# Folding the window sums through W2 every four steps instead of every two, with a full-width W2/b2 stationary operand and a diagonal degree matrix

A Trainium2 kernel in raw Bass, reviewed for correctness before it was run.

## The reference

~~~python
import numpy as np
import jax
import jax.numpy as jnp
def _softmax(x, axis=-1):
    return jax.nn.softmax(x, axis=axis)
def _gelu(x):
    return jax.nn.gelu(x, approximate=True)
def _silu(x):
    return jax.nn.silu(x)
def _sigmoid(x):
    return jax.nn.sigmoid(x)
def _layernorm(x, axis=-1, eps=1e-05):
    m = jnp.mean(x, axis=axis, keepdims=True)
    v = jnp.var(x, axis=axis, keepdims=True)
    return (x - m) / jnp.sqrt(v + eps)
def _scatter_add(tgt, idx, src, axis=0):
    return tgt.at[idx].add(src)
def _segment_sum(src, seg, n):
    return jax.ops.segment_sum(src, seg, n)
kernel_name = 'mk_gnn_preln_d1_gnn_r8_d8cb73'
def setup_inputs(seed: int=0):
    np.random.seed(seed)
    _w = jnp.asarray
    def _rec_inputs():
        import jax
        import jax.numpy as jnp
        _gk = jax.random.key(seed)
        x = -0.0001006 + 1 * jax.random.normal(jax.random.fold_in(_gk, 1), (12500, 48), jnp.float32)
        src = jax.random.randint(jax.random.fold_in(_gk, 2), (400000,), 0, 12500, jnp.int32)
        dst = jnp.minimum((12500 * jax.random.uniform(jax.random.fold_in(_gk, 3), (400000,)) ** 2.0).astype(jnp.int32), 99999)
        _o = jnp.argsort(dst, stable=True)
        src = src[_o]
        dst = dst[_o]
        edge_attr_32 = 0.000189758 + 1.00013 * jax.random.normal(jax.random.fold_in(_gk, 11), (400000, 32), jnp.float32)
        return (x, src, dst, edge_attr_32)
    x, src, dst, edge_attr_32 = _rec_inputs()
    def _L0_gnn_setup():
        import jax, jax.numpy as jnp
        import numpy as np
        N_NODES = 12500
        key = jax.random.key(seed)
        k1, k2, k3, k4, k5, k6 = jax.random.split(key, 6)
        node_dim, edge_dim, hidden = (48, 32, 128)
        E = 200000
        x = jax.random.normal(k1, (N_NODES, node_dim), dtype=jnp.float32)
        edge_index = jax.random.randint(k2, (2, E), 0, N_NODES, dtype=jnp.int64)
        edge_attr = jax.random.normal(k3, (E, edge_dim), dtype=jnp.float32)
        in_dim = 2 * node_dim + edge_dim
        s1 = 1.0 / np.sqrt(in_dim)
        s2 = 1.0 / np.sqrt(hidden)
        W1 = jax.random.uniform(k4, (in_dim, hidden), minval=-s1, maxval=s1, dtype=jnp.float32)
        b1 = jax.random.uniform(k5, (hidden,), minval=-s1, maxval=s1, dtype=jnp.float32)
        W2 = jax.random.uniform(k6, (hidden, node_dim), minval=-s2, maxval=s2, dtype=jnp.float32)
        b2 = jnp.zeros((node_dim,), dtype=jnp.float32)
        return {'x': x, 'edge_index': edge_index, 'edge_attr': edge_attr, 'W1': W1, 'b1': b1, 'W2': W2, 'b2': b2}
    _L0_gnn_all = _L0_gnn_setup()
    _L0_gnn_in = {k: v for k, v in _L0_gnn_all.items() if k in ('W1', 'b1', 'W2', 'b2')}
    del _L0_gnn_all
    return {'x': x, 'src': src, 'dst': dst, 'edge_attr_32': edge_attr_32, 'L0_gnn_W1': _L0_gnn_in['W1'], 'L0_gnn_b1': _L0_gnn_in['b1'], 'L0_gnn_W2': _L0_gnn_in['W2'], 'L0_gnn_b2': _L0_gnn_in['b2']}
def reference(x, src, dst, edge_attr_32, L0_gnn_W1, L0_gnn_b1, L0_gnn_W2, L0_gnn_b2):
    import jax
    import jax.numpy as jnp
    def _L0_gnn_ref(x, edge_index, edge_attr, W1, b1, W2, b2):
        import jax, jax.numpy as jnp
        import numpy as np
        N_NODES = 12500
        src, dst = (edge_index[0], edge_index[1])
        x_i = x[dst]
        x_j = x[src]
        tmp = jnp.concatenate([x_i, x_j, edge_attr], axis=1)
        h = jax.nn.relu(tmp @ W1 + b1)
        msg = h @ W2 + b2
        out = jax.ops.segment_sum(msg, dst, num_segments=N_NODES)
        return out
    edge_index = jnp.stack([src, dst])
    h = jnp.maximum(_layernorm(x, axis=-1), 0.0)
    x = x + _L0_gnn_ref(h, edge_index, edge_attr_32, L0_gnn_W1, L0_gnn_b1, L0_gnn_W2, L0_gnn_b2)
    return x
_drawn_inputs = setup_inputs
def setup_inputs(seed=0):
    import zlib
    import numpy as np
    out = dict(_drawn_inputs(seed))
    spreads = {'L0_gnn_b2': (0.0, 0.1)}
    factors = {}
    for name, (base, spread) in spreads.items():
        noise = np.random.default_rng([zlib.crc32(name.encode()), seed]).standard_normal(out[name].shape)
        drawn = base * np.exp(spread * noise) if base else spread * noise
        out[name] = jnp.asarray(drawn.astype(out[name].dtype))
    for name, factor in factors.items():
        out[name] = (out[name] * factor).astype(out[name].dtype)
    return out
~~~

## The kernel before

This version passed the check below.

Parts that the change does not touch are left out, as marked.

~~~python
from contextlib import ExitStack
import concourse.bass as bass
from concourse import mybir
F32 = mybir.dt.float32
I32 = mybir.dt.int32
F32R = mybir.dt.float32r
ALU = mybir.AluOpType
ACT = mybir.ActivationFunctionType
AX = mybir.AxisListType
ds = bass.ds
P = 128
BANK = 512
TILES = 4
SLOTS = 4
WIN = 48
EPS = 1e-5
PAD_NODE = 64
PERIOD = 8
BLOCKS = 9
RUN_PARTS = (6, 5)
PARTS = sum(RUN_PARTS)
LOW_BITS = 12
SPLIT_BITS = 6
WORD_SHIFT = 12
FIELD_SHIFT = 24
FIELD_MARK = 1 << FIELD_SHIFT + SPLIT_BITS - 1
HT_SLOTS = 4
EARLY = 16
EARLY_A = 32
EARLY_B = 8
EARLY_C = 24
LEAD = 4
STEP_TILES = (4, 3, 3, 3)
ROUND = len(STEP_TILES)
ROUND_TILES = sum(STEP_TILES)
LEAD_TILES = LEAD // ROUND * ROUND_TILES
GATHER_TILES = PERIOD // ROUND * ROUND_TILES
CYCLE_TILES = GATHER_TILES + TILES
CYCLES = 101
EXTRA = 8
EXTRA_TILES = EXTRA // ROUND * ROUND_TILES
PAD_TILES = 4
COUNT_PIECES = 16
ALL_TILES = EARLY * TILES + LEAD_TILES + CYCLES * CYCLE_TILES - TILES + EXTRA_TILES
def gnn(nc, x_rows, x_main, x_last, x_t, src_t, src_p, dst_t, dst_n, edge_t, w1, b1, w2, b2, out_t):
# ... lines 46 to 84 left out
    a_table = nc.dram_tensor("a_table", [padded, hidden], F32).ap()
    b_table = nc.dram_tensor("b_table", [padded, hidden], F32).ap()
    dst_row = nc.dram_tensor("dst_row", [P, n_tiles], F32).ap()
    key_row = nc.dram_tensor("key_row", [P, p_cols], F32).ap()
    base_row = nc.dram_tensor("base_row", [1, groups], F32).ap()
    ctx = ExitStack()
    with ctx:
        def sb(name, shape, dt=F32):
            return ctx.enter_context(nc.sbuf_tensor(name, shape, dt))
        def sem(name):
            return ctx.enter_context(nc.semaphore(name))
# ... lines 96 to 98 left out
        dst_rel = sb("dst_rel", [P, n_tiles])
        gath = sb("gath", [P, SLOTS, TILES, hidden])
        lhs = sb("lhs", [k_rows, SLOTS, e_cols])
        rhs = sb("rhs", [k_rows, SLOTS, hidden])
        onehot = sb("onehot", [P, SLOTS, TILES, WIN])
        deg = sb("deg", [WIN, SLOTS])
        b2_deg = sb("b2_deg", [e_row + WIN, 2, feat])
        pair_ident = sb("pair_ident", [e_row + WIN, 2 * WIN])
        sums = sb("sums", [P, 2 * WIN])
        sums_p = sb("sums_p", [P, WIN])
        idx = sb("idx", [P, SLOTS, TILES], I32)
        work = sb("work", [P, node_tiles * feat])
        h_tab = sb("h_tab", [P, BLOCKS * PARTS, words], F32R)
        early_c = sb("early_c", [P, EARLY_C, feat])
        early_stat = sb("early_stat", [P, 5, early_tiles])
# ... lines 114 to 122 left out
        sq_sb = sb("sq_sb", [P, 16, feat])
        stat = sb("stat", [P, 5, chunk_tiles])
        ident_r = sb("ident_r", [P, P], F32R)
        h_t = sb("h_t", [h_rows, HT_SLOTS, 2 * P], F32R)
        w_raw = sb("w_raw", [h_rows, 2, hidden])
        w_ab = sb("w_ab", [h_rows, 2, 2, hidden], F32R)
        w2_sb = sb("w2_sb", [hidden, feat])
        b2_bc = sb("b2_bc", [P, feat])
        ident = sb("ident", [P, P])
        ones_col = sb("ones_col", [P, 1])
        iota_gen = sb("iota_gen", [P, gen_cols])
        iota_part = sb("iota_part", [P, 1])
        base_f = sb("base_f", [1, groups])
        base_i = sb("base_i", [1, groups], I32)
# ... lines 137 to 140 left out
        settled = sb("settled", [1, 1], I32)
        gen_idx = sb("gen_idx", [P, 2], I32)
        gen_dst = sb("gen_dst", [P, 2])
        gen_rel = sb("gen_rel", [P, gen_k])
        gen_off = sb("gen_off", [P, gen_k])
        gen_msg = sb("gen_msg", [P, feat])
        out_sb = nodes[0:feat, 0:n_nodes]
        half_stage = chunk_tiles * 2 * hidden
        ab_stage = nodes[:, 0:2 * half_stage].rearrange("p (b j t h) -> p b j t h", b=2, j=chunk_tiles, t=2)
        win_at = 2 * half_stage
        slot_cols = [STEP_TILES[u % ROUND] * P for u in range(SLOTS)]
        slot_at = [win_at + sum(slot_cols[0:u]) for u in range(SLOTS)]
        dst_bc = [nodes[e_row:e_row + WIN, slot_at[u]:slot_at[u] + slot_cols[u]] for u in range(SLOTS)]
# ... lines 154 to 199 left out
        gen_a = gath[:, 2, 0, :]
        gen_zt = gath[:, 3, 0, :]
        ps = ctx.enter_context(nc.psum_tensor("ps", [P, 8, BANK], F32))
        ps_ab = ps[:, 0:4, :].rearrange("p s (j w) -> p s j w", j=2)
        ps_ht = ps[0:2 * feat, 4:6, 0:2 * P]
        ps_z = ps[:, 0:2, :]
        ps_sum = ps[:, 2, 0:2 * WIN]
        ps_out = ps[0:feat, 3, 0:2 * WIN]
        ps_sum_p = ps[:, 2, 2 * WIN:3 * WIN]
        ps_out_p = ps[0:feat, 3, 2 * WIN:3 * WIN]
        ps_cov = ps[0:1, 4, 0:1]
        ps_run = ps[:, 4:6, 0:RUN_PARTS[0] * words]
        ps_p = ps[:, 6, :]
        iota_ps = ps[:, 7, 0:WIN]
        key_iota_ps = ps[:, 7, WIN:WIN + BLOCKS]
        stores = ((0, 3), (3, 7))
# ... lines 216 to 218 left out
        w_in, we_in, w2_in = sem("w_in"), sem("we_in"), sem("w2_in")
        dst_in, dst_nat_in, src_in = sem("dst_in"), sem("dst_nat_in"), sem("src_in")
        dst_float, dst_row_stored = sem("dst_float"), sem("dst_row_stored")
        tail_zero, ident_zero, ident_ready = sem("tail_zero"), sem("ident_zero"), sem("ident_ready")
        ones_ready, iota_ready, iota_copied = sem("ones_ready"), sem("iota_ready"), sem("iota_copied")
        base_step, base_ready, base_stored, base_spread = sem("base_step"), sem("base_ready"), sem("base_stored"), sem("base_spread")
        rel_ready, pair_zero, pair_ready = sem("rel_ready"), sem("pair_zero"), sem("pair_ready")
        first_ready, inside_step = sem("first_ready"), sem("inside_step")
        cov_summed, flag_ready = sem("cov_summed"), sem("flag_ready")
        settled_step, settled_ready = sem("settled_step"), sem("settled_ready")
        stat_step, var_ready, std_ready, rstd_ready = sem("stat_step"), sem("var_ready"), sem("std_ready"), sem("rstd_ready")
        h_ready, h_turned, ht_ready = sem("h_ready"), sem("h_turned"), sem("ht_ready")
        prod_ready, ab_ready = sem("prod_ready"), sem("ab_ready")
# ... lines 232 to 313 left out
        def _(sp):
# ... lines 315 to 328 left out
            sp.dma_start(key_sb[:, 0, :].bitcast(I32), src_p).then_inc(src_in, 16)
            for s in range(SLOTS):
                sp.dma_start(rhs[e_row:k_rows, s, :], w1[2 * feat:2 * feat + edge_feat, :]).then_inc(we_in, 16)
            sp.dma_start(rhs_p[0:feat, :], w1[feat:2 * feat, :]).then_inc(we_in, 16)
            sp.dma_start(rhs_p[feat:e_row, :], w1[2 * feat:2 * feat + edge_feat // 2, :]).then_inc(we_in, 16)
            sp.dma_start(rhs_p[e_row + WIN:P, :], w1[2 * feat + edge_feat // 2:2 * feat + edge_feat, :]).then_inc(we_in, 16)
            sp.dma_start(w2_sb[:], w2).then_inc(w2_in, 16)
            sp.dma_start(b2_bc[:], b2.partition_broadcast(P)).then_inc(w2_in, 16)
            def load_edges(k, it, first):
                s, u = it * PERIOD + k, k % SLOTS
                if not first:
                    sp.wait_ge(z_ready, s - SLOTS + 1)
                cols = step_tiles(k) * P
                sp.dma_start(dst_bc[u], dst_flat[:, ds(tile_of(k, it) * P, cols)].partition_broadcast(WIN)
                             ).then_inc(dst_loaded[u], 16)
                sp.dma_start(lhs[e_row:k_rows, u, 0:cols], edge_t[:, ds(tile_of(k, it) * P, cols)]).then_inc(loaded[u], 16)
            def load_key(c, it, first=False):
                n = c + it
                if not first:
                    sp.wait_ge(p_hot_ready, TILES * n)
                sp.dma_start(p_key, key_flat[:, ds(n * e_cols, e_cols)].partition_broadcast(P)).then_inc(p_key_in, 16)
            for c in range(chunks):
                if c == 2:
                    sp.wait_ge(base_ready, 1)
                    sp.dma_start(base_row, base_f[:]).then_inc(base_stored, 16)
                if c == 3:
                    sp.wait_ge(base_stored, 16)
                    sp.dma_start(base_bc, base_row.partition_broadcast(P)).then_inc(base_spread, 16)
                    sp.wait_ge(dst_float, 1)
                    sp.dma_start(dst_row, dst_nat).then_inc(dst_row_stored, 16)
# ... lines 359 to 522 left out
        def _(act):
# ... lines 524 to 573 left out
            act.wait_ge(iota_ready, 4)
            nc.scalar.copy(iota_ps, iota_gen[:, 0:WIN]).then_inc(iota_copied, 1)
            nc.scalar.copy(key_iota_ps, key_iota[:]).then_inc(iota_copied, 1)
            act.wait_ge(w2_in, 32)
            for k in range(len(stores)):
                act.wait_ge(b_stored[k][0], 16 * ((chunks + 1) // 2))
                act.wait_ge(b_stored[k][1], 16 * (chunks // 2))
                act.wait_ge(a_stored[k][0], 16 * ((chunks + 1) // 2))
                act.wait_ge(a_stored[k][1], 16 * (chunks // 2))
            act.wait_ge(rel_ready, kinds)
            act.wait_ge(first_ready, 1)
            def take_idx(k, it):
                s, u, n = it * PERIOD + k, k % SLOTS, step_tiles(k)
                act.wait_ge(summed, s - SLOTS + 1)
                nc.scalar.copy(idx[:, u, 0:n], src_sb[:, ds(tile_of(k, it), n)]).then_inc(idx_ready, 1)
            def weigh_b2(k, it):
                s, u = it * PERIOD + k, k % SLOTS
                act.wait_ge(hott_ready, s + 1)
                if k >= 4:
                    act.wait_ge(folded, it * (PERIOD // 2) + k // 2 - 1)
                act.sem_inc(waited)
                r = e_row * (k % 2)
                nc.scalar.activation(b2_deg[r:r + WIN, k // 2 % 2, :], b2_bc[0:WIN, :], ACT.Copy, scale=deg[:, u:u + 1]
                                     ).then_inc(b2_ready, 1)
            def rectify(k, it):
                s, u = it * PERIOD + k, k % SLOTS
                act.wait_ge(z_added, s + 1)
                z = gath[:, u, 0:step_tiles(k), :]
                nc.scalar.activation(z, z, ACT.Relu).then_inc(r_ready, 1)
            def copy_sums(k, it):
                act.wait_ge(summed, it * PERIOD + k + 1)
                nc.scalar.copy(sums[:], ps_sum).then_inc(sums_copied, 1)
            def copy_sums_tail(place):
                act.wait_ge(p_summed, place + 1)
                nc.scalar.copy(sums_p[:], ps_sum_p).then_inc(p_copied, 1)
            def pick(r, c, it):
                n, t, q = c + it, r // 2, r % 2
                act.wait_ge(p_run_done, n * runs + r + 1)
                act.wait_ge(p_mask_ready, n + 1)
                if q == 0 and (t >= 2 or c):
                    act.wait_ge(p_h_ready, n * TILES + t - 1)
                act.sem_inc(waited)
                for j in range(RUN_PARTS[q]):
                    at_j = RUN_PARTS[0] * q + j
                    m = nc.scalar.activation(p_sel[:, t % 2, :, at_j], ps_run[:, q, j * words:(j + 1) * words], ACT.Copy,
                                             scale=p_mask[:, at_j, t:t + 1])
                m.then_inc(p_picked, 1)
            def keep_tail_h(place):
                act.wait_ge(p_dst_hot_t, place + 1)
                act.wait_ge(p_turned, place + 1)
                nc.scalar.copy(p_lhs[0:feat, :], ps_p[0:feat, :]).then_inc(p_lhs_ready, 1)
            def keep_early(c, it):
                if c:
                    act.wait_ge(p_turned, place_e(c - 1, it) + 1)
                else:
                    act.wait_ge(early_ready, 3)
                nc.scalar.copy(early_now[:], early_h[:, ds(it * TILES + c * TILES, TILES), :]).then_inc(early_kept, 1)
            def rectify_tail(place, first=False):
                if not first:
                    act.wait_ge(p_folded, place)
                act.sem_inc(waited)
                nc.scalar.activation(p_b2_deg[e_row:e_row + WIN, :], b2_bc[e_row:e_row + WIN, :], ACT.Copy,
                                     scale=p_deg[e_row:e_row + WIN, :]).then_inc(p_b2_ready, 1)
                act.wait_ge(p_z_ready, place + 1)
                nc.scalar.activation(p_r, ps_p.rearrange("p (t h) -> p t h", t=TILES), ACT.Relu).then_inc(p_r_ready, 1)
            def cycle(c, it, first=False, final=False):
                for j in range(PERIOD + EXTRA if final else PERIOD):
# ... lines 641 to 644 left out
                        weigh_b2(k - 3, it)
                        rectify(k - 3, it)
                    if j == 0 and not first:
                        pick(runs - 1, c - 1, it)
                    if j > 0 and not final:
                        pick(j - 1, c, it)
                    if j % 2 == 0:
                        copy_sums(k - 3, it)
                    if j == 0 and c > 1:
                        copy_sums_tail(place_p(c - 2, it))
                    if j == 4 and 0 < c <= EARLY:
                        copy_sums_tail(place_e(c - 1, it))
                    if j == 0 and 0 < c <= EARLY:
                        keep_tail_h(place_e(c - 1, it))
                    if j == 2 and 0 < c <= EARLY:
                        rectify_tail(place_e(c - 1, it), c == 1)
                    if j == 4 and not first:
                        keep_tail_h(place_p(c - 1, it))
# ... lines 663 to 680 left out
            act.wait_ge(early_ready, 2)
            act.dma_start(out_sb[:, bc_at:n_nodes], x_t[:, bc_at:n_nodes]).then_inc(xt_in, 16)
            cycle(0, 0, first=True)
            cycle(1, 0)
# ... lines 685 to 688 left out
            with act.Fori(0, cycles - 3 - EARLY) as it:
                cycle(EARLY + 2, it)
            cycle(cycles - 1, 0, final=True)
            for k in range(fetched, fetched + 3):
                weigh_b2(k - 3, 0)
                rectify(k - 3, 0)
                if k % 2 == 0:
                    copy_sums(k - 3, 0)
                if k == fetched:
                    copy_sums_tail(place_p(items - 1, 0))
            act.wait_ge(flag_ready, 1)
            outside = act.value_load(flag[0:1, 0:1], min_val=0, max_val=n_edges)
            with act.If(outside > 0):
                with act.Fori(0, true_tiles) as t:
                    act.wait_ge(g_step, 6 * t + 6)
                    nc.scalar.activation(gen_z, gen_z, ACT.Relu).then_inc(g_r, 1)
                    act.wait_ge(g_turned, t + 1)
                    nc.scalar.copy(gen_zt, ps[:, 1, 0:P]).then_inc(g_rt, 1)
            with act.Else():
                act.nop()
        @block.vector
        def _(dve):
            def stats(c, between=None, aside=None):
                xc = x_sb[:, c * chunk_tiles:(c + 1) * chunk_tiles, :]
                nc.vector.tensor_reduce(stat[:, 0, :], xc, AX.X, ALU.add).then_inc(stat_step, 1)
                if between is not None:
                    split_lo(between)
# ... lines 716 to 767 left out
            def early_stats(q):
# ... lines 769 to 774 left out
                nc.vector.scalar_tensor_tensor(
                    xc, early_stat[:, 0, part].unsqueeze(2).to_broadcast([P, count, feat]), -1.0 / feat, xc,
                    ALU.mult, ALU.add).then_inc(early_step, 1)
                dve.wait_ge(early_step, 4 * q + 2)
                nc.vector.tensor_tensor(sq, xc, xc, ALU.mult).then_inc(early_step, 1)
                dve.wait_ge(early_step, 4 * q + 3)
                nc.vector.tensor_reduce(early_stat[:, 1, part], sq, AX.X, ALU.add).then_inc(early_step, 1)
                dve.wait_ge(early_step, 4 * q + 4)
                nc.vector.tensor_scalar(early_stat[:, 2, part], early_stat[:, 1, part], 1.0 / feat, EPS, ALU.mult, ALU.add
                                        ).then_inc(early_var, 1)
            nc.vector.memset(w_raw[:], 0.0).then_inc(pads_zero, 1)
            nc.vector.memset(h_t[2 * feat:h_rows, :, :].bitcast(F32), 1.0).then_inc(pads_zero, 1)
            nc.vector.memset(lhs[0:e_row, :, :], 0.0).then_inc(ones_ready, 1)
            dve.wait_ge(x_first, 16)
            stats(0)
            write_h(0)
            dve.wait_ge(w_hi_ready, 1)
            nc.vector.tensor_tensor(w_ab[:, 1, :, :], w_raw[:], w_ab[:, 0, :, :].bitcast(F32), ALU.subtract
                                    ).then_inc(w_lo_ready, 1)
            dve.wait_ge(x_second, 16)
            def set_pair():
                nc.vector.memset(rhs[0:e_row, :, :], 0.0).then_inc(ones_ready, 1)
                nc.vector.memset(b2_deg[:], 0.0).then_inc(pair_zero, 1)
                nc.vector.memset(pair_ident[:], 0.0).then_inc(pair_zero, 1)
                dve.wait_ge(ident_ready, 1)
                dve.wait_ge(pair_zero, 2)
                nc.vector.tensor_copy(pair_ident[0:WIN, 0:WIN], ident[0:WIN, 0:WIN]).then_inc(pair_ready, 1)
                nc.vector.tensor_copy(pair_ident[e_row:e_row + WIN, WIN:2 * WIN],
                                      ident[e_row:e_row + WIN, e_row:e_row + WIN]).then_inc(pair_ready, 1)
                nc.vector.memset(h_tab[:, node_tiles:BLOCKS * PARTS, :].bitcast(F32), 0.0).then_inc(wide_zero, 1)
            stats(1, 0, set_pair)
            write_h(1)
            dve.wait_ge(x_rest, 16)
            dve.wait_ge(x_tail, 16)
            def find_bases():
                dve.wait_ge(dst_in, 16)
                for tiles, bases in zip(by_kind(dst_sb[0:1, :]), bases_by_kind(base_f[:])):
                    nc.vector.tensor_scalar(bases, tiles[..., 0], float(n_nodes - WIN), None, ALU.min).then_inc(base_step, 1)
                dve.wait_ge(base_step, kinds)
                nc.vector.tensor_copy(base_i[:], base_f[:]).then_inc(base_ready, 1)
# ... lines 815 to 817 left out
            def split_keys():
                dve.wait_ge(src_in, 32)
                src_f, part_f, key_f = key_sb[:, 0, :].bitcast(I32), key_sb[:, 1, :], key_sb[:, 2, :]
                nc.vector.tensor_scalar(part_f, src_f, 1.0 / span, 0.25 / span - 0.5, ALU.mult, ALU.add).then_inc(key_step, 1)
                dve.wait_ge(key_step, 1)
                nc.vector.tensor_scalar(part_f, part_f, float(3 << 22), None, ALU.add).then_inc(key_step, 1)
# ... lines 824 to 899 left out
            def make_hot_t(k, it):
# ... lines 901 to 903 left out
                if k >= SLOTS:
                    dve.wait_ge(z_ready, s - SLOTS + 1)
                    dve.wait_ge(b2_ready, s - SLOTS + 1)
                cols = step_tiles(k) * P
                nc.vector.tensor_scalar(lhs[0:WIN, u, 0:cols], dst_bc[u], first_node[:, ds(g, 1)], None,
                                        ALU.is_equal, ALU.add, accum_out=deg[:, u:u + 1]).then_inc(hott_ready, 1)
            def add_z(k, it):
                s, u = it * PERIOD + k, k % SLOTS
                dve.wait_ge(z_ready, s + 1)
                n = step_tiles(k)
                dve.wait_ge(gathered[u], 16 * n * fills(k, it))
                z = gath[:, u, 0:n, :].rearrange("p t h -> p (t h)")
                nc.vector.tensor_tensor(z, ps_z[:, k % 2, 0:n * P], z, ALU.add).then_inc(z_added, 1)
            def add_out(k, it, after_p=None, beside_p=None):
                bases = [dve.value_load(base_i[0:1, ds(group_of(k - 1 + h, it), 1)], min_val=0, max_val=n_nodes - WIN)
                         for h in range(2)]
                dve.wait_ge(folded, it * (PERIOD // 2) + k // 2 + 1)
                if beside_p is not None:
                    dve.wait_ge(p_folded, beside_p + 1)
                if after_p is not None:
                    dve.wait_ge(p_out_added, after_p + 1)
                for h in range(2):
                    if k > 1 or h:
                        dve.wait_ge(out_added, it * PERIOD + k - 1 + h)
                    nc.vector.tensor_tensor(out_sb[:, ds(bases[h], WIN)], ps_out[:, h * WIN:(h + 1) * WIN],
                                            out_sb[:, ds(bases[h], WIN)], ALU.add).then_inc(out_added, 1)
            def key_hot(t, c, it):
                n = c + it
                if t == 0:
                    dve.wait_ge(p_key_in, 16 * (n + 1))
                if t >= 2 or c:
# ... lines 935 to 1004 left out
            def cycle(c, it, first=False, final=False, more=True):
                for j in range(PERIOD + EXTRA if final else PERIOD):
# ... lines 1007 to 1029 left out
                        sum_picked(1, c, it)
                    if j == 7 and more:
                        key_hot(0, c + 1, it)
                    make_hot(k, it)
                    make_hot_t(k, it)
                    ends_e = 0 < c <= EARLY
                    if j % 2:
                        beside, after = None, None
                        if c > 1:
                            beside, after = {1: (place_p(c - 2, it), None), 3: (None, place_p(c - 2, it))}.get(j, (None, None))
                        if ends_e and j == 5:
                            beside = place_e(c - 1, it)
                        if ends_e and j == 7:
                            after = place_e(c - 1, it)
                        if k == 5:
                            dve.wait_ge(xt_in, 64)
                        add_out(k - 4, it, after, beside)
                    if j == 1 and c > 1:
                        add_out_tail(p_group(c - 2, it), place_p(c - 2, it), it, k - 4)
                    if j == 5 and ends_e:
                        add_out_tail(c - 1 + it, place_e(c - 1, it), it, k - 4)
                    if j == 7 and c < EARLY:
                        dst_hot_t_tail(c + it, place_e(c, it), first)
                    if j == 0 and not final:
                        part_masks(c, it)
                    if first and j == 4:
                        early_stats(4)
# ... lines 1057 to 1092 left out
                cycle(EARLY + 2, it)
            cycle(cycles - 2, 0, more=False)
            cycle(cycles - 1, 0, final=True, more=False)
            for k in range(fetched, fetched + 3):
                add_z(k - 3, 0)
                if k % 2:
                    add_out(k - 4, 0, None, place_p(items - 1, 0))
                    add_out_tail(p_group(items - 1, 0), place_p(items - 1, 0), 0, k - 4)
            add_out(fetched - 1, 0, place_p(items - 1, 0))
            dve.wait_ge(flag_ready, 1)
            outside = dve.value_load(flag[0:1, 0:1], min_val=0, max_val=n_edges)
            with dve.If(outside > 0):
                dve.wait_ge(iota_ready, 6)
                with dve.Fori(0, true_tiles) as t:
                    dve.wait_ge(g_idx_in, 32 * (t + 1))
                    nc.vector.tensor_scalar(gen_dst[:, 0:1], dst_rel[:, ds(t, 1)], 0.0, None, ALU.is_ge).then_inc(g_step, 1)
                    dve.wait_ge(g_step, 6 * t + 1)
                    nc.vector.scalar_tensor_tensor(gen_dst[:, 1:2], dst_rel[:, ds(t, 1)], float(WIN), gen_dst[:, 0:1],
# ... lines 1111 to 1115 left out
                    nc.vector.scalar_tensor_tensor(gen_dst[:, 1:2], gen_idx[:, 1:2], 1.0, gen_dst[:, 0:1],
                                                   ALU.add, ALU.mult).then_inc(g_step, 1)
                    dve.wait_ge(g_step, 6 * t + 4)
                    nc.vector.scalar_tensor_tensor(gen_rel[:], gen_dst[:, 1:2].to_broadcast([P, gen_k]), -1.0,
                                                   gen_off[:], ALU.add, ALU.subtract)
                    dve.wait_ge(g_gathered, 32 * (t + 1))
                    dve.wait_ge(g_z, t + 1)
                    nc.vector.tensor_tensor(gen_z, ps[:, 0, 0:hidden], gen_b, ALU.add).then_inc(g_step, 1)
                    dve.wait_ge(g_step, 6 * t + 5)
                    nc.vector.tensor_tensor(gen_z, gen_z, gen_a, ALU.add).then_inc(g_step, 1)
                    dve.wait_ge(g_prod, t + 1)
                    nc.vector.tensor_tensor(gen_msg[:], ps[:, 2, 0:feat], b2_bc[:], ALU.add).then_inc(g_msg, 1)
                    dve.wait_ge(g_step, 6 * t + 6)
                    dve.sem_inc(waited)
                    with dve.Fori(0, rounds) as r:
                        k = t * rounds + r
                        nc.vector.tensor_tensor(gen_oh[:], iota_gen[:].unsqueeze(1).to_broadcast([P, gen_k, gen_cols]),
                                                gen_rel[:].unsqueeze(2).to_broadcast([P, gen_k, gen_cols]),
# ... lines 1134 to 1137 left out
                        part = out_sb[:, ds(r * (gen_k * gen_cols), gen_k * gen_cols)].rearrange(
                            "p (k n) -> p k n", k=gen_k)
                        nc.vector.tensor_tensor(part, ps[0:feat, 3:3 + gen_k, 0:gen_cols], part, ALU.add).then_inc(g_acc, 1)
                        dve.wait_ge(g_acc, k + 1)
            with dve.Else():
                dve.nop()
        @block.tensor
        def _(pe):
# ... lines 1146 to 1175 left out
            pe.wait_ge(we_in, 16 * SLOTS + 48)
            pe.wait_ge(w2_in, 32)
            pe.wait_ge(ab_ready, chunks * units)
            def make_z(k, it):
# ... lines 1180 to 1183 left out
                for t in range(step_tiles(k)):
                    mm = nc.tensor.matmul(ps_z[:, k % 2, t * P:(t + 1) * P], lhs[:, u, t * P:(t + 1) * P],
                                          rhs[:, u, :], start=True, stop=True)
                mm.then_inc(z_ready, 1)
            def make_sums(k, it):
                s, u = it * PERIOD + k, k % SLOTS
                pe.wait_ge(r_ready, s + 1)
                for t in range(step_tiles(k)):
                    mm = nc.tensor.matmul(ps_sum[:, k % 2 * WIN:(k % 2 + 1) * WIN], gath[:, u, t, :], onehot[:, u, t, :],
                                          start=(t == 0), stop=(t == step_tiles(k) - 1))
                mm.then_inc(summed, 1)
            def fold(k, it):
                pe.wait_ge(sums_copied, it * (PERIOD // 2) + k // 2 + 1)
                nc.tensor.matmul(ps_out, w2_sb[:], sums[:], start=True, stop=False)
                nc.tensor.matmul(ps_out, b2_deg[:, k // 2 % 2, :], pair_ident[:], start=False, stop=True
                                 ).then_inc(folded, 1)
            def run_p(r, c, it):
                n, t, q = c + it, r // 2, r % 2
                if r >= 2 or c:
                    pe.wait_ge(p_picked, n * runs + r - 1)
                for i in range(BLOCKS):
                    first, m = i + RUN_PARTS[0] * BLOCKS * q, RUN_PARTS[q]
                    mm = nc.tensor.matmul(
                        ps_run[:, q, 0:m * words].rearrange("p (j w) -> p j w", j=m), p_hot[:, t % 2, i, :],
                        h_tab[:, first:first + BLOCKS * (m - 1) + 1:BLOCKS, :],
                        start=(i == 0), stop=(i == BLOCKS - 1))
                mm.then_inc(p_run_done, 1)
            def turn_p(c, it):
                pe.wait_ge(p_unpacked, 2 * (c + it + 1))
                pe.sem_inc(waited)
                for t in range(TILES):
                    mm = nc.tensor.transpose(ps_p[0:feat, t * P:(t + 1) * P], p_h[:, t, :], ident[:])
                mm.then_inc(p_turned, 1)
            def turn_e(c, it):
                pe.wait_ge(early_kept, c + it + 1)
                pe.sem_inc(waited)
                for t in range(TILES):
                    mm = nc.tensor.transpose(ps_p[0:feat, t * P:(t + 1) * P], early_now[:, t, :], ident[:])
                mm.then_inc(p_turned, 1)
            def make_z_tail(place):
                pe.wait_ge(p_lhs_ready, place + 1)
                for t in range(TILES):
                    mm = nc.tensor.matmul(ps_p[:, t * P:(t + 1) * P], p_lhs[:, t * P:(t + 1) * P], rhs_p[:],
                                          start=True, stop=True)
                mm.then_inc(p_z_ready, 1)
            def make_sums_tail(place):
                pe.wait_ge(p_r_ready, place + 1)
                pe.wait_ge(p_dst_hot, place + 1)
                for t in range(TILES):
                    mm = nc.tensor.matmul(ps_sum_p, p_r[:, t, :], p_onehot[:, t, :], start=(t == 0), stop=(t == TILES - 1))
                mm.then_inc(p_summed, 1)
            def fold_tail(place):
                pe.wait_ge(p_copied, place + 1)
                pe.wait_ge(p_b2_ready, place + 1)
                nc.tensor.matmul(ps_out_p, w2_sb[:], sums_p[:], start=True, stop=False)
                nc.tensor.matmul(ps_out_p, p_b2_deg[e_row:e_row + WIN, :], ident[e_row:e_row + WIN, e_row:e_row + WIN],
                                 start=False, stop=True).then_inc(p_folded, 1)
            def count_all():
                pe.wait_ge(inside_step, 2 * COUNT_PIECES + 1)
                pe.wait_ge(p_picked, items * runs)
                nc.tensor.matmul(ps_cov, covered[:], ones_col[:], start=True, stop=True).then_inc(cov_summed, 1)
            def cycle(c, it, first=False, final=False):
                ends_e = 0 < c <= EARLY
                for j in range(PERIOD + EXTRA if final else PERIOD):
# ... lines 1248 to 1258 left out
                    if j == 7 and not first:
                        make_sums_tail(place_p(c - 1, it))
                    if j == 7 and c < EARLY:
                        turn_e(c, it)
                    if not final:
                        run_p(j, c, it)
                    if j % 2 == 0:
                        fold(k - 3, it)
                    if final and j == 2:
                        count_all()
                    if j == 0 and c > 1:
                        fold_tail(place_p(c - 2, it))
                    if j == 4 and ends_e:
                        fold_tail(place_e(c - 1, it))
            pe.wait_ge(pair_ready, 2)
            make_z(0, 0)
            make_z(1, 0)
            make_sums(0, 0)
            make_z(2, 0)
            pe.wait_ge(wide_zero, 1)
            pe.wait_ge(words_kept, chunks)
# ... lines 1280 to 1287 left out
                cycle(EARLY + 2, it)
            cycle(cycles - 1, 0, final=True)
            for k in range(fetched, fetched + 3):
                if k == fetched:
                    make_z(k - 1, 0)
                make_sums(k - 3, 0)
                if k % 2 == 0:
                    fold(k - 3, 0)
                if k == fetched:
                    fold_tail(place_p(items - 1, 0))
            pe.wait_ge(flag_ready, 1)
            outside = pe.value_load(flag[0:1, 0:1], min_val=0, max_val=n_edges)
            with pe.If(outside > 0):
                pe.wait_ge(out_added, fetched)
                pe.wait_ge(p_out_added, items + EARLY)
                with pe.Fori(0, true_tiles) as t:
                    pe.wait_ge(g_e_in, 16 * (t + 1))
                    pe.sem_inc(waited)
                    nc.tensor.matmul(ps[:, 0, 0:hidden], lhs[e_row:k_rows, 1, 0:P], rhs[e_row:k_rows, 0, :],
                                     start=True, stop=True).then_inc(g_z, 1)
                    pe.wait_ge(g_r, t + 1)
                    nc.tensor.transpose(ps[:, 1, 0:P], gen_z, ident[:]).then_inc(g_turned, 1)
                    pe.wait_ge(g_rt, t + 1)
                    nc.tensor.matmul(ps[:, 2, 0:feat], gen_zt, w2_sb[:], start=True, stop=True).then_inc(g_prod, 1)
                    pe.wait_ge(g_msg, t + 1)
                    pe.sem_inc(waited)
                    with pe.Fori(0, rounds) as r:
                        pe.wait_ge(g_hot, t * rounds + r + 1)
                        for k in range(gen_k):
                            mm = nc.tensor.matmul(ps[0:feat, 3 + k, 0:gen_cols], gen_msg[:], gen_oh[:, k, :].bitcast(F32),
                                                  start=True, stop=True)
                        mm.then_inc(g_sum, 1)
            with pe.Else():
                pe.nop()
_INS = ["x_rows", "x_main", "x_last", "x_t", "src_t", "src_p", "dst_t", "dst_n", "edge_t", "w1", "b1", "w2", "b2"]
def layouts(x, src, dst, edge, w1, b1, w2, b2):
    import numpy as np
    x = np.asarray(x)
# ... lines 1326 to 1337 left out
def kernel(x, src, dst, edge_attr_32, L0_gnn_W1, L0_gnn_b1, L0_gnn_W2, L0_gnn_b2):
# ... lines 1339 to 1344 left out
    for name, a in zip(_INS, given):
        arrays[f"in_{name}"] = a
        args.append(nc.dram_tensor(f"in_{name}", a.shape, mybir.dt.from_np(a.dtype), kind="ExternalInput").ap())
    out = nc.dram_tensor("out_t", given[3].shape, F32, kind="ExternalOutput").ap()
# ... lines 1349 to 1352 left out
~~~

## The change

The change halves the number of W2 folds. Four consecutive steps now leave their 48-column window sums side by side in PSUM, one ScalarE copy evacuates all 192 columns, and two matmuls apply W2 and b2 to them together. The b2 term becomes a broadcast b2 matrix times a diagonal matrix of window degrees, and both stationary operands are zero-padded to 128 columns. VectorE adds the results two steps later than before, and the last fold goes to another PSUM bank.

~~~diff
--- before.py
+++ after.py
@@ -28,8 +28,9 @@
 EARLY = 16
 EARLY_A = 32
 EARLY_B = 8
 EARLY_C = 24
+FOLD = 4
 LEAD = 4
 STEP_TILES = (4, 3, 3, 3)
 ROUND = len(STEP_TILES)
 ROUND_TILES = sum(STEP_TILES)
@@ -101,11 +102,10 @@
         lhs = sb("lhs", [k_rows, SLOTS, e_cols])
         rhs = sb("rhs", [k_rows, SLOTS, hidden])
         onehot = sb("onehot", [P, SLOTS, TILES, WIN])
         deg = sb("deg", [WIN, SLOTS])
-        b2_deg = sb("b2_deg", [e_row + WIN, 2, feat])
-        pair_ident = sb("pair_ident", [e_row + WIN, 2 * WIN])
-        sums = sb("sums", [P, 2 * WIN])
+        deg_diag = sb("deg_diag", [P, 2, FOLD * WIN])
+        sums = sb("sums", [P, FOLD * WIN])
         sums_p = sb("sums_p", [P, WIN])
         idx = sb("idx", [P, SLOTS, TILES], I32)
         work = sb("work", [P, node_tiles * feat])
         h_tab = sb("h_tab", [P, BLOCKS * PARTS, words], F32R)
@@ -125,10 +125,10 @@
         ident_r = sb("ident_r", [P, P], F32R)
         h_t = sb("h_t", [h_rows, HT_SLOTS, 2 * P], F32R)
         w_raw = sb("w_raw", [h_rows, 2, hidden])
         w_ab = sb("w_ab", [h_rows, 2, 2, hidden], F32R)
-        w2_sb = sb("w2_sb", [hidden, feat])
-        b2_bc = sb("b2_bc", [P, feat])
+        w2_wide = sb("w2_wide", [hidden, P])
+        b2_wide = sb("b2_wide", [P, P])
         ident = sb("ident", [P, P])
         ones_col = sb("ones_col", [P, 1])
         iota_gen = sb("iota_gen", [P, gen_cols])
         iota_part = sb("iota_part", [P, 1])
@@ -143,8 +143,9 @@
         gen_dst = sb("gen_dst", [P, 2])
         gen_rel = sb("gen_rel", [P, gen_k])
         gen_off = sb("gen_off", [P, gen_k])
         gen_msg = sb("gen_msg", [P, feat])
+        w2_sb, b2_bc = w2_wide[:, 0:feat], b2_wide[:, 0:feat]
         out_sb = nodes[0:feat, 0:n_nodes]
         half_stage = chunk_tiles * 2 * hidden
         ab_stage = nodes[:, 0:2 * half_stage].rearrange("p (b j t h) -> p b j t h", b=2, j=chunk_tiles, t=2)
         win_at = 2 * half_stage
@@ -202,12 +203,13 @@
         ps = ctx.enter_context(nc.psum_tensor("ps", [P, 8, BANK], F32))
         ps_ab = ps[:, 0:4, :].rearrange("p s (j w) -> p s j w", j=2)
         ps_ht = ps[0:2 * feat, 4:6, 0:2 * P]
         ps_z = ps[:, 0:2, :]
-        ps_sum = ps[:, 2, 0:2 * WIN]
-        ps_out = ps[0:feat, 3, 0:2 * WIN]
-        ps_sum_p = ps[:, 2, 2 * WIN:3 * WIN]
-        ps_out_p = ps[0:feat, 3, 2 * WIN:3 * WIN]
+        ps_sum = ps[:, 2, 0:FOLD * WIN]
+        ps_out = ps[:, 3, 0:FOLD * WIN]
+        ps_end = ps[:, 5, 0:FOLD * WIN]
+        ps_sum_p = ps[:, 2, FOLD * WIN:(FOLD + 1) * WIN]
+        ps_out_p = ps[0:feat, 3, FOLD * WIN:(FOLD + 1) * WIN]
         ps_cov = ps[0:1, 4, 0:1]
         ps_run = ps[:, 4:6, 0:RUN_PARTS[0] * words]
         ps_p = ps[:, 6, :]
         iota_ps = ps[:, 7, 0:WIN]
@@ -221,9 +223,9 @@
         dst_float, dst_row_stored = sem("dst_float"), sem("dst_row_stored")
         tail_zero, ident_zero, ident_ready = sem("tail_zero"), sem("ident_zero"), sem("ident_ready")
         ones_ready, iota_ready, iota_copied = sem("ones_ready"), sem("iota_ready"), sem("iota_copied")
         base_step, base_ready, base_stored, base_spread = sem("base_step"), sem("base_ready"), sem("base_stored"), sem("base_spread")
-        rel_ready, pair_zero, pair_ready = sem("rel_ready"), sem("pair_zero"), sem("pair_ready")
+        rel_ready, wide_ready = sem("rel_ready"), sem("wide_ready")
         first_ready, inside_step = sem("first_ready"), sem("inside_step")
         cov_summed, flag_ready = sem("cov_summed"), sem("flag_ready")
         settled_step, settled_ready = sem("settled_step"), sem("settled_ready")
         stat_step, var_ready, std_ready, rstd_ready = sem("stat_step"), sem("var_ready"), sem("std_ready"), sem("rstd_ready")
@@ -331,10 +333,10 @@
                 sp.dma_start(rhs[e_row:k_rows, s, :], w1[2 * feat:2 * feat + edge_feat, :]).then_inc(we_in, 16)
             sp.dma_start(rhs_p[0:feat, :], w1[feat:2 * feat, :]).then_inc(we_in, 16)
             sp.dma_start(rhs_p[feat:e_row, :], w1[2 * feat:2 * feat + edge_feat // 2, :]).then_inc(we_in, 16)
             sp.dma_start(rhs_p[e_row + WIN:P, :], w1[2 * feat + edge_feat // 2:2 * feat + edge_feat, :]).then_inc(we_in, 16)
-            sp.dma_start(w2_sb[:], w2).then_inc(w2_in, 16)
-            sp.dma_start(b2_bc[:], b2.partition_broadcast(P)).then_inc(w2_in, 16)
+            sp.dma_start(w2_sb, w2).then_inc(w2_in, 16)
+            sp.dma_start(b2_bc, b2.partition_broadcast(P)).then_inc(w2_in, 16)
             def load_edges(k, it, first):
                 s, u = it * PERIOD + k, k % SLOTS
                 if not first:
                     sp.wait_ge(z_ready, s - SLOTS + 1)
@@ -588,24 +590,26 @@
                 nc.scalar.copy(idx[:, u, 0:n], src_sb[:, ds(tile_of(k, it), n)]).then_inc(idx_ready, 1)
             def weigh_b2(k, it):
                 s, u = it * PERIOD + k, k % SLOTS
                 act.wait_ge(hott_ready, s + 1)
-                if k >= 4:
-                    act.wait_ge(folded, it * (PERIOD // 2) + k // 2 - 1)
+                if k >= 2 * FOLD:
+                    act.wait_ge(folded, it * (PERIOD // FOLD) + k // FOLD - 1)
                 act.sem_inc(waited)
-                r = e_row * (k % 2)
-                nc.scalar.activation(b2_deg[r:r + WIN, k // 2 % 2, :], b2_bc[0:WIN, :], ACT.Copy, scale=deg[:, u:u + 1]
-                                     ).then_inc(b2_ready, 1)
+                c0 = k % FOLD * WIN
+                nc.scalar.activation(deg_diag[0:WIN, k // FOLD % 2, c0:c0 + WIN], ident[0:WIN, 0:WIN], ACT.Copy,
+                                     scale=deg[:, u:u + 1]).then_inc(b2_ready, 1)
             def rectify(k, it):
                 s, u = it * PERIOD + k, k % SLOTS
                 act.wait_ge(z_added, s + 1)
                 z = gath[:, u, 0:step_tiles(k), :]
                 nc.scalar.activation(z, z, ACT.Relu).then_inc(r_ready, 1)
-            def copy_sums(k, it):
+            def copy_sums(k, it, n=FOLD):
                 act.wait_ge(summed, it * PERIOD + k + 1)
-                nc.scalar.copy(sums[:], ps_sum).then_inc(sums_copied, 1)
-            def copy_sums_tail(place):
+                nc.scalar.copy(sums[:, 0:n * WIN], ps_sum[:, 0:n * WIN]).then_inc(sums_copied, 1)
+            def copy_sums_tail(place, k, it):
                 act.wait_ge(p_summed, place + 1)
+                act.wait_ge(summed, it * PERIOD + k + 1)
+                act.sem_inc(waited)
                 nc.scalar.copy(sums_p[:], ps_sum_p).then_inc(p_copied, 1)
             def pick(r, c, it):
                 n, t, q = c + it, r // 2, r % 2
                 act.wait_ge(p_run_done, n * runs + r + 1)
@@ -647,14 +651,14 @@
                     if j == 0 and not first:
                         pick(runs - 1, c - 1, it)
                     if j > 0 and not final:
                         pick(j - 1, c, it)
-                    if j % 2 == 0:
+                    if (k - 3) % FOLD == FOLD - 1:
                         copy_sums(k - 3, it)
                     if j == 0 and c > 1:
-                        copy_sums_tail(place_p(c - 2, it))
+                        copy_sums_tail(place_p(c - 2, it), k - 3, it)
                     if j == 4 and 0 < c <= EARLY:
-                        copy_sums_tail(place_e(c - 1, it))
+                        copy_sums_tail(place_e(c - 1, it), k - 3, it)
                     if j == 0 and 0 < c <= EARLY:
                         keep_tail_h(place_e(c - 1, it))
                     if j == 2 and 0 < c <= EARLY:
                         rectify_tail(place_e(c - 1, it), c == 1)
@@ -691,12 +695,12 @@
             cycle(cycles - 1, 0, final=True)
             for k in range(fetched, fetched + 3):
                 weigh_b2(k - 3, 0)
                 rectify(k - 3, 0)
-                if k % 2 == 0:
-                    copy_sums(k - 3, 0)
+                if (k - 3) % FOLD == FOLD - 1 or k - 3 == fetched - 1:
+                    copy_sums(k - 3, 0, (k - 3) % FOLD + 1)
                 if k == fetched:
-                    copy_sums_tail(place_p(items - 1, 0))
+                    copy_sums_tail(place_p(items - 1, 0), k - 3, 0)
             act.wait_ge(flag_ready, 1)
             outside = act.value_load(flag[0:1, 0:1], min_val=0, max_val=n_edges)
             with act.If(outside > 0):
                 with act.Fori(0, true_tiles) as t:
@@ -793,15 +797,11 @@
                                     ).then_inc(w_lo_ready, 1)
             dve.wait_ge(x_second, 16)
             def set_pair():
                 nc.vector.memset(rhs[0:e_row, :, :], 0.0).then_inc(ones_ready, 1)
-                nc.vector.memset(b2_deg[:], 0.0).then_inc(pair_zero, 1)
-                nc.vector.memset(pair_ident[:], 0.0).then_inc(pair_zero, 1)
-                dve.wait_ge(ident_ready, 1)
-                dve.wait_ge(pair_zero, 2)
-                nc.vector.tensor_copy(pair_ident[0:WIN, 0:WIN], ident[0:WIN, 0:WIN]).then_inc(pair_ready, 1)
-                nc.vector.tensor_copy(pair_ident[e_row:e_row + WIN, WIN:2 * WIN],
-                                      ident[e_row:e_row + WIN, e_row:e_row + WIN]).then_inc(pair_ready, 1)
+                nc.vector.memset(deg_diag[:], 0.0).then_inc(wide_ready, 1)
+                nc.vector.memset(w2_wide[:, feat:P], 0.0).then_inc(wide_ready, 1)
+                nc.vector.memset(b2_wide[:, feat:P], 0.0).then_inc(wide_ready, 1)
                 nc.vector.memset(h_tab[:, node_tiles:BLOCKS * PARTS, :].bitcast(F32), 0.0).then_inc(wide_zero, 1)
             stats(1, 0, set_pair)
             write_h(1)
             dve.wait_ge(x_rest, 16)
@@ -916,17 +916,19 @@
                 nc.vector.tensor_tensor(z, ps_z[:, k % 2, 0:n * P], z, ALU.add).then_inc(z_added, 1)
             def add_out(k, it, after_p=None, beside_p=None):
                 bases = [dve.value_load(base_i[0:1, ds(group_of(k - 1 + h, it), 1)], min_val=0, max_val=n_nodes - WIN)
                          for h in range(2)]
-                dve.wait_ge(folded, it * (PERIOD // 2) + k // 2 + 1)
+                dve.wait_ge(folded, it * (PERIOD // FOLD) + k // FOLD + 1)
                 if beside_p is not None:
                     dve.wait_ge(p_folded, beside_p + 1)
                 if after_p is not None:
                     dve.wait_ge(p_out_added, after_p + 1)
                 for h in range(2):
                     if k > 1 or h:
                         dve.wait_ge(out_added, it * PERIOD + k - 1 + h)
-                    nc.vector.tensor_tensor(out_sb[:, ds(bases[h], WIN)], ps_out[:, h * WIN:(h + 1) * WIN],
+                    c0 = (k - 1 + h) % FOLD * WIN
+                    at_out = ps_end if k // FOLD == (fetched - 1) // FOLD else ps_out
+                    nc.vector.tensor_tensor(out_sb[:, ds(bases[h], WIN)], at_out[0:feat, c0:c0 + WIN],
                                             out_sb[:, ds(bases[h], WIN)], ALU.add).then_inc(out_added, 1)
             def key_hot(t, c, it):
                 n = c + it
                 if t == 0:
@@ -1032,23 +1034,23 @@
                         key_hot(0, c + 1, it)
                     make_hot(k, it)
                     make_hot_t(k, it)
                     ends_e = 0 < c <= EARLY
-                    if j % 2:
+                    if j % 2 and k > 6:
                         beside, after = None, None
                         if c > 1:
                             beside, after = {1: (place_p(c - 2, it), None), 3: (None, place_p(c - 2, it))}.get(j, (None, None))
                         if ends_e and j == 5:
                             beside = place_e(c - 1, it)
                         if ends_e and j == 7:
                             after = place_e(c - 1, it)
-                        if k == 5:
+                        if k == 7:
                             dve.wait_ge(xt_in, 64)
-                        add_out(k - 4, it, after, beside)
+                        add_out(k - 6, it, after, beside)
                     if j == 1 and c > 1:
-                        add_out_tail(p_group(c - 2, it), place_p(c - 2, it), it, k - 4)
+                        add_out_tail(p_group(c - 2, it), place_p(c - 2, it), it, k - 6)
                     if j == 5 and ends_e:
-                        add_out_tail(c - 1 + it, place_e(c - 1, it), it, k - 4)
+                        add_out_tail(c - 1 + it, place_e(c - 1, it), it, k - 6)
                     if j == 7 and c < EARLY:
                         dst_hot_t_tail(c + it, place_e(c, it), first)
                     if j == 0 and not final:
                         part_masks(c, it)
@@ -1095,11 +1097,12 @@
             cycle(cycles - 1, 0, final=True, more=False)
             for k in range(fetched, fetched + 3):
                 add_z(k - 3, 0)
                 if k % 2:
-                    add_out(k - 4, 0, None, place_p(items - 1, 0))
-                    add_out_tail(p_group(items - 1, 0), place_p(items - 1, 0), 0, k - 4)
-            add_out(fetched - 1, 0, place_p(items - 1, 0))
+                    add_out(k - 6, 0, None, place_p(items - 1, 0))
+                    add_out_tail(p_group(items - 1, 0), place_p(items - 1, 0), 0, k - 6)
+            add_out(fetched - 3, 0, place_p(items - 1, 0))
+            add_out(fetched - 1, 0)
             dve.wait_ge(flag_ready, 1)
             outside = dve.value_load(flag[0:1, 0:1], min_val=0, max_val=n_edges)
             with dve.If(outside > 0):
                 dve.wait_ge(iota_ready, 6)
@@ -1123,9 +1126,9 @@
                     nc.vector.tensor_tensor(gen_z, ps[:, 0, 0:hidden], gen_b, ALU.add).then_inc(g_step, 1)
                     dve.wait_ge(g_step, 6 * t + 5)
                     nc.vector.tensor_tensor(gen_z, gen_z, gen_a, ALU.add).then_inc(g_step, 1)
                     dve.wait_ge(g_prod, t + 1)
-                    nc.vector.tensor_tensor(gen_msg[:], ps[:, 2, 0:feat], b2_bc[:], ALU.add).then_inc(g_msg, 1)
+                    nc.vector.tensor_tensor(gen_msg[:], ps[:, 2, 0:feat], b2_bc, ALU.add).then_inc(g_msg, 1)
                     dve.wait_ge(g_step, 6 * t + 6)
                     dve.sem_inc(waited)
                     with dve.Fori(0, rounds) as r:
                         k = t * rounds + r
@@ -1188,16 +1191,17 @@
             def make_sums(k, it):
                 s, u = it * PERIOD + k, k % SLOTS
                 pe.wait_ge(r_ready, s + 1)
                 for t in range(step_tiles(k)):
-                    mm = nc.tensor.matmul(ps_sum[:, k % 2 * WIN:(k % 2 + 1) * WIN], gath[:, u, t, :], onehot[:, u, t, :],
+                    mm = nc.tensor.matmul(ps_sum[:, k % FOLD * WIN:(k % FOLD + 1) * WIN], gath[:, u, t, :], onehot[:, u, t, :],
                                           start=(t == 0), stop=(t == step_tiles(k) - 1))
                 mm.then_inc(summed, 1)
-            def fold(k, it):
-                pe.wait_ge(sums_copied, it * (PERIOD // 2) + k // 2 + 1)
-                nc.tensor.matmul(ps_out, w2_sb[:], sums[:], start=True, stop=False)
-                nc.tensor.matmul(ps_out, b2_deg[:, k // 2 % 2, :], pair_ident[:], start=False, stop=True
-                                 ).then_inc(folded, 1)
+            def fold(k, it, n=FOLD):
+                to = ps_end if k == fetched - 1 else ps_out
+                pe.wait_ge(sums_copied, it * (PERIOD // FOLD) + k // FOLD + 1)
+                nc.tensor.matmul(to[:, 0:n * WIN], w2_wide[:], sums[:, 0:n * WIN], start=True, stop=False)
+                nc.tensor.matmul(to[:, 0:n * WIN], b2_wide[:], deg_diag[:, k // FOLD % 2, 0:n * WIN],
+                                 start=False, stop=True).then_inc(folded, 1)
             def run_p(r, c, it):
                 n, t, q = c + it, r // 2, r % 2
                 if r >= 2 or c:
                     pe.wait_ge(p_picked, n * runs + r - 1)
@@ -1234,9 +1238,9 @@
                 mm.then_inc(p_summed, 1)
             def fold_tail(place):
                 pe.wait_ge(p_copied, place + 1)
                 pe.wait_ge(p_b2_ready, place + 1)
-                nc.tensor.matmul(ps_out_p, w2_sb[:], sums_p[:], start=True, stop=False)
+                nc.tensor.matmul(ps_out_p, w2_sb, sums_p[:], start=True, stop=False)
                 nc.tensor.matmul(ps_out_p, p_b2_deg[e_row:e_row + WIN, :], ident[e_row:e_row + WIN, e_row:e_row + WIN],
                                  start=False, stop=True).then_inc(p_folded, 1)
             def count_all():
                 pe.wait_ge(inside_step, 2 * COUNT_PIECES + 1)
@@ -1261,17 +1265,17 @@
                     if j == 7 and c < EARLY:
                         turn_e(c, it)
                     if not final:
                         run_p(j, c, it)
-                    if j % 2 == 0:
+                    if (k - 3) % FOLD == FOLD - 1:
                         fold(k - 3, it)
                     if final and j == 2:
                         count_all()
                     if j == 0 and c > 1:
                         fold_tail(place_p(c - 2, it))
                     if j == 4 and ends_e:
                         fold_tail(place_e(c - 1, it))
-            pe.wait_ge(pair_ready, 2)
+            pe.wait_ge(wide_ready, 3)
             make_z(0, 0)
             make_z(1, 0)
             make_sums(0, 0)
             make_z(2, 0)
@@ -1290,10 +1294,10 @@
             for k in range(fetched, fetched + 3):
                 if k == fetched:
                     make_z(k - 1, 0)
                 make_sums(k - 3, 0)
-                if k % 2 == 0:
-                    fold(k - 3, 0)
+                if (k - 3) % FOLD == FOLD - 1 or k - 3 == fetched - 1:
+                    fold(k - 3, 0, (k - 3) % FOLD + 1)
                 if k == fetched:
                     fold_tail(place_p(items - 1, 0))
             pe.wait_ge(flag_ready, 1)
             outside = pe.value_load(flag[0:1, 0:1], min_val=0, max_val=n_edges)
@@ -1307,9 +1311,9 @@
                                      start=True, stop=True).then_inc(g_z, 1)
                     pe.wait_ge(g_r, t + 1)
                     nc.tensor.transpose(ps[:, 1, 0:P], gen_z, ident[:]).then_inc(g_turned, 1)
                     pe.wait_ge(g_rt, t + 1)
-                    nc.tensor.matmul(ps[:, 2, 0:feat], gen_zt, w2_sb[:], start=True, stop=True).then_inc(g_prod, 1)
+                    nc.tensor.matmul(ps[:, 2, 0:feat], gen_zt, w2_sb, start=True, stop=True).then_inc(g_prod, 1)
                     pe.wait_ge(g_msg, t + 1)
                     pe.sem_inc(waited)
                     with pe.Fori(0, rounds) as r:
                         pe.wait_ge(g_hot, t * rounds + r + 1)
~~~

## The check

The check is the build for the chip, then a run in the instruction-level simulator with its race detector on. The run must end, and the outputs must be finite and agree with the reference within bounds. The ways it can end:

A. it passes
B. a data race: two accesses to the same memory (SBUF, PSUM or DRAM) that nothing orders, a PSUM bank conflict among them
C. a semaphore race: a wait that different increments can meet, or an increment or clear that is not ordered with a wait and can change what the wait sees
D. deadlock or hang: instructions wait on each other for ever, whether the build finds the cycle, the simulator stops, or the run times out
E. NaN or inf turns up in an output or on the way
F. wrong values: finite, but they differ from the reference by more than the check allows
G. a read of memory that was never written or still holds another tile's data, or an access out of bounds
H. the build refuses the kernel: no space, an operand or instruction that the hardware rules do not allow, or a check of the builder such as low-precision accumulation
I. the chip stops the program with an error

## The review, before the run

Step indices are `k = 4 + 8c + j`, inferred from the prologue and the drain. The final cycle has 16 steps, so `fetched` = 4 + 101·8 + 8 = 820. The tile count agrees: 3129 = 3125 + 4.

**Fold counts.** `(k - 3) % FOLD == FOLD - 1` holds at j = 2 and 6, and in the final cycle at 10 and 14 as well, so there are two copies and two folds per cycle and four in the final one. This matches `it * (PERIOD // FOLD)`. The drain handles 817, 818 and 819 and folds once, at 819, with n = 4. That gives 205 folds, and `add_out(817)` and `add_out(819)` wait for `folded` ≥ 205. Loop trips shift k by 8, so column and parity indices stay static.

**add_out coverage.** Odd k from 7 to 819 gives 1 to 813, k = 821 gives 815, and 817 and 819 follow. That is 820 increments, which meets `pe.wait_ge(out_added, fetched)`. The `xt_in` wait moved to k = 7, the new first use.

**Bank 3 (`ps_out`, `ps_out_p`).**
- `fold(7)` needs `sums_copied`, then `summed(7)`, `r_ready(7)` and `z_added(7)`. VectorE issues `add_z(7)` at iteration 10, after `add_out(3)` at iteration 9. The same chain holds each period.
- `fold_tail` at j = 0 and 4 follows `copy_sums_tail`, which comes after `rectify(k - 3)` and therefore after VectorE's previous odd-step read.
- The next `add_out` waits on `p_folded` through `beside_p`.
- A tail's start flag clears bits, not data, so unread fold columns survive. Each accumulating pair is adjacent on TensorE.

**Bank 2 (`ps_sum`, `ps_sum_p`).** Removing `copy_sums` at j = 0 and 4 would have let `copy_sums_tail` read while `make_sums(k - 3)` writes. The added `act.wait_ge(summed, it * PERIOD + k + 1)` closes this. The next writer needs a later `rectify` or `rectify_tail`. The old code waited on the same value at the same place, so no new cycle appears.

**Bank 5 (`ps_end`).** It shares a bank with odd `run_p` outputs. `count_all` has already waited for `p_picked` ≥ `items * runs`, and the final cycle issues no `run_p`. `fold` selects it at k = 819, and `add_out` for k // 4 = 204, which agree.

**`sums`.** `copy_sums(k)` waits for `summed(k)`, which TensorE increments after `fold(k - 4)`.

**`deg_diag`.** It is double-buffered. `weigh_b2(8)` waits for `folded` ≥ 1, the previous user of parity 0. ScalarE writes all four blocks before the `sums_copied` that fold waits on. VectorE's memset precedes `hott_ready`, and TensorE waits for `wide_ready` ≥ 3.

**Mathematics and initialisation.** Every row of `b2_wide` is b2, so its product with diag(deg) gives b2[m]·deg[n]. Rows 48 to 127 of `deg_diag` are zero. The pad columns of `w2_wide` and `b2_wide` are zeroed and disjoint from the DMA columns. Only `at_out[0:feat, ...]` is read. 192 + 48 columns fit a 512-column bank.

**Dropped `ident_ready` wait.** ScalarE now reads `ident`. It starts only after the `a_stored`/`b_stored` waits, which depend on products of transposed h. Those presumably depend on `ident_r`, which should come from `ident`. Those lines are hidden, but the chain looks sound.

**Lag of the tail adds.** `add_out_tail` now receives `k - 6`, the step just added, and `after_p` still protects overlapping windows. Both drain adds keep their `out_added` waits.

**Space.** Net SBUF growth is about 1.8 KB per partition. The total is not visible.

The least trusted place is the pair of implicit orders that the removed copies at j = 0 and 4 supplied, together with hidden users of `out_added` that might assume the old four-step lag. At j = 3 and 7 VectorE still waits on a fold from the step before. At j = 1 and 5 the tail waits cover the cycles that have tails. No visible buffer loses its ordering.

A 0.74, B 0.08, C 0.01, D 0.05, E 0.01, F 0.04, G 0.02, H 0.04, I 0.01

Forecast: A

## The result

The version passed the check. It also gave the right result on a Trainium2 chip.

## Why

The step index follows from the printed prologue and drain: iteration j of cycle c handles k = 4 + 8c + j, so `fetched` is 4 + 101·8 + 8 = 820. The bodies of some iterations are left out. Where `add_z` stands in the cycle is read from the drain, where it precedes `add_out`.

**The lag of six in `add_out(k - 6, it, after, beside)`.** This is the tightest place.
- The fold of group g (steps 4g to 4g+3) is issued by TensorE at k = 4g+6. The next one is issued at k = 4g+10.
- VectorE reads group g at k = 4g+7 and k = 4g+9, which lies between the two.
- The read at 4g+7 waits for `folded`. That fold needs `add_z(4g+3)`, which VectorE issues at 4g+6, so the producer comes earlier in VectorE's order.
- The next fold needs `sums_copied`, `summed`, `r_ready` and then `add_z(4g+7)`. VectorE issues that at 4g+10, after its last read of group g.

Both neighbouring lags would break (not run). With `k - 4` and the guard lowered to match, `add_out(1)` at k = 5 would stand before `add_z(3)` at k = 6 in VectorE's order. It would wait for a fold that needs that later instruction, which is a deadlock. With `k - 8`, `add_out(3)` would come at k = 11, and no visible wait would hold back the fold at k = 10 that overwrites its columns.

**The start of the output adds.** `if j % 2 and k > 6:` skips k = 5, so the first call is at k = 7. The wait moved with it: `if k == 7:` guards `dve.wait_ge(xt_in, 64)`. Left at `k == 5`, it would sit inside a branch never taken with that value, and the first add would lose its visible order against the load of `x_t` (not run).

**Bank 2, where copies were removed.** In a cycle the copies now fall at j = 2 and 6, and in the final cycle at 10 and 14 as well. At j = 0 and 4 the old `copy_sums` also kept `copy_sums_tail` off the bank while `make_sums(k - 3)` was writing it. The new line `act.wait_ge(summed, it * PERIOD + k + 1)` in `copy_sums_tail` restores that order. Without it, ScalarE could read the bank while TensorE wrote other columns of it (not run).

**Four windows in one bank.** A `start=True` matmul clears written-bits over the bank and leaves the data, as the Trainium skill's page "PSUM — Partial Sum Buffer" states. Each window's matmuls are consecutive on TensorE and no finished window is accumulated onto again, so earlier windows survive until the copy.

**Bank 3 tails.** `fold_tail` waits for `p_copied`. ScalarE issues that copy after `rectify(k - 3)`, and so after VectorE's preceding `add_out`. The next `add_out` waits for `p_folded` through `beside_p`.

**`deg_diag`.** With `if k >= 2 * FOLD:`, step 8 waits for `folded` ≥ 1, which is the fold that read the same half. The memset makes rows 48 to 127 zero. Each column then has at most one nonzero term, and the product is b2[m]·deg[n]. Without the memset the 128-row contraction would read unwritten memory (not run).

**Counts.** There are two folds in each of 100 cycles, four in the final one and one in the drain, 205 in all. `add_out(817)` and `add_out(819)` wait for 205 and read `ps_end`, the bank `fold(819)` wrote. All 820 steps are added.

**Not settled.** The line that orders ScalarE's new read of `ident` is not visible; the race detector's pass shows only that it complained of nothing. Since 820 is a multiple of 4, the partial fold with n < 4 was never exercised. Whether the `outside > 0` branch ran is not shown.

## On a chip

A simulator pass leaves open whether an unordered pair in one PSUM bank remains on a path that the run did not take; where two engines use the same bank and quadrant at the same time, the skill's PSUM page says, this ends in a collision error and mostly wrong data. Here the reported Trainium2 run gave the right result, which supports the orders traced in the code for those inputs but not for the partial fold or, if it was not taken, the fallback branch.

## The review in hindsight

The forecast was right. The deciding step was to ask what the removed copies had also been ordering: "Removing `copy_sums` at j = 0 and 4 would have let `copy_sums_tail` read while `make_sums(k - 3)` writes", closed by the added `summed` wait. The count of 205 folds and 820 adds, and the agreement of the two `ps_end` conditions, also held up.

One real gap is the deadlock side of the lag. The review says "At j = 3 and 7 VectorE still waits on a fold from the step before" and stops there. It did not show that this fold needs nothing VectorE issues later. Placing `add_z(4g+3)` at 4g+6 and `add_out` at 4g+7 would have closed the visible part of it and, together with the review's own chain for bank 3, would have shown that the lag of six is bounded from both sides.

The order for `ident` was marked as a presumption, which was fair given the hidden lines.

## What to carry to other kernels

When a batch size in a software pipeline changes, recompute the consumer's lag from both sides: those of the producer's inputs that the consumer's engine issues must precede the waiting consumer there, and the last read must be ordered by waits before the next overwrite. When an instruction is removed, list every later access its wait was also ordering, particularly other columns of the same PSUM bank, and give that access the wait. Move one-time waits along with the first use they guard.
